# Four-layer graph network with multi-head attention over a dense adjacency matrix

A Trainium2 kernel in raw Bass, and a series of changes to it. Each change is traced through the code, then its result is given.

The kernel runs a graph convolution, a multi-head attention layer and further graph convolutions over 16 tiles of 128 nodes, keeping activations in `x` and a bf16 copy of the adjacency in `adj`. Operands are split into high and low fp16 halves; the scalar engine makes most high halves, and the vector engine and the pool engine make the low ones. The `sp` queue loads inputs and, from the second layer on, transposes each split tile into `xt` by DMA, from which the tensor engine's `project` reads. Attention runs in 8 groups of 16 steps through four-slot rings. Many buffers share bytes in `arena`, `ring_a`, `y` and `rho`, and counting semaphores such as `s_hi`, `s_lo`, `s_tc`, `s_norm` and `s_w` order the engines.

## The inputs

The reference program's inputs, by name, type and shape:

~~~text
x: float32 [2048, 256]
adj: float32 [2048, 2048]
L0_gnn_W: float32 [8, 256, 32]
L0_gnn_b: float32 [8, 32]
L1_gnn_W: float32 [256, 1024]
L1_gnn_a: float32 [4, 512, 1]
L2_gnn_W1: float32 [512, 256]
L2_gnn_b1: float32 [256]
L2_gnn_W2: float32 [512, 256]
L2_gnn_b2: float32 [256]
L3_gnn_W: float32 [256, 256]
~~~

## The kernel

This version passes the check below. Parts that the changes do not touch are left out, as marked.

~~~python
import math
from contextlib import ExitStack
import concourse.bass as bass
from concourse import mybir
def graph_stack(nc, x_in, xt_in, adj_in, w0_in, b0_in, w1_in, a_in, w2a_in, b1_in, w2b_in, b2_in, w3_in, out):
    F32, F16, BF16 = mybir.dt.float32, mybir.dt.float16, mybir.dt.bfloat16
    ALU, ACT, AX = mybir.AluOpType, mybir.ActivationFunctionType, mybir.AxisListType
    P = 128
    N, D = x_in.shape
    T = N // P
    H, A2 = a_in.shape[0], a_in.shape[1]
    K2 = D // P
    R = 4
    CH = 2 * R * P
    BANKS = CH // P
    SLOTS = 4
    GROUPS = (N // CH) * H
    STEPS = GROUPS * T
    PW = D + 2
    WS = 64.0
    LCAP = 6 * math.log(2.0)
    SLOPE = 0.01
    EPS = 1e-5
    AHEAD = 3
    WARM = 36
    FRONT = 192
    POOL_LOWS = 6
    NL = 16
    LW = N // (NL // 2)
    JH = T // 2
    FIRST_LOADS = (0, 2, 1, 3)
    ctx = ExitStack()
    with ctx:
        def sb(name, shape, dt):
            return ctx.enter_context(nc.sbuf_tensor(name, shape, dt))
        def sem(name):
            return ctx.enter_context(nc.semaphore(name))
        adj = sb("adj", [P, T, N], BF16)
        x = sb("x", [P, T, D], F32)
        arena = sb("arena", [P, 2 * T * H * PW // 2], F32)
        w0 = sb("w0", [P, 2, K2, D], F16)
        w1 = sb("w1", [P, 2, K2, H * D], F16)
        w2a = sb("w2a", [P, 2, K2, 2 * D], F16)
        w2b = sb("w2b", [P, 2, K2, 2 * D], F16)
        w3 = sb("w3", [P, 2, K2, D], F16)
        rho = sb("rho", [P, 2, CH], F32)
        ring_a = sb("ring_a", [P, SLOTS, CH], F32)
        ring_hl = sb("ring_hl", [P, SLOTS, 2, CH], F16)
        ident = sb("ident", [P, P], F16)
        ident_f = sb("ident_f", [P, P], F32)
        head_of = sb("head_of", [P, H], F32)
# ... lines 52 to 63 left out
        b12 = w0[:, :, :, :].rearrange("p a k f -> p (a k f)").bitcast(F32).rearrange("p (a f) -> p a f", a=2)
        warm = y[:, 0, 0:P // 2].bitcast(F16)
        neghalf = sb("neghalf", [P, T], F32)
        deg = sb("deg", [P, T], F32)
# ... lines 68 to 70 left out
        dis2w = sb("dis2w", [P, T], F32)
        wa = sb("wa", [P, K2, 2, H], F32)
        was = sb("was", [P, 2, K2, 2, H], F16)
        sd = sb("sd", [P, 2, H, T], F32)
        dall = sd[:, 1, :, :].rearrange("p h t -> p t h")
# ... lines 76 to 82 left out
        ps = ctx.enter_context(nc.psum_tensor("ps", [P, 8, 512], F32))
        s_dram = nc.dram_tensor("s_scratch", [H, N], F32, kind="Internal").ap()
        def part(base, words, dt, text, **kw):
            v = base[:, words[0]:words[1]]
            if dt is not F32:
                v = v.bitcast(dt)
            return v.rearrange(text, **kw) if text else v
        LOW, ROW = D, 2 * D + 8
        PSET = T * ROW // 2
        pset = [part(arena, (s * PSET, (s + 1) * PSET), F16, "p (t f) -> p t f", t=T) for s in range(2)]
        own = part(arena, (2 * PSET, 2 * PSET + T * D), F32, "p (t f) -> p t f", t=T)
        hid = part(arena, (2 * PSET + T * D, 2 * PSET + 2 * T * D), F32, "p (t f) -> p t f", t=T)
        STAGES = 4
        SW = JH * LW
        stage = part(arena, (PSET, PSET + STAGES * SW), F32, "p (s w) -> p s w", s=STAGES)
        w1f = part(arena, (PSET + STAGES * SW, PSET + STAGES * SW + K2 * H * D), F32, "p (k h f) -> p k h f", k=K2, h=H)
        o = PSET + STAGES * SW + K2 * H * D
        w1ff = w1f.rearrange("p k h f -> p k (h f)")
        xts = part(arena, (PSET + STAGES * SW, PSET + STAGES * SW + T * D), F32, "p (t c) -> p t c", t=T)
        abc = part(arena, (o, o + H * A2), F32, "p (h s f) -> p h s f", h=H, s=2)
        VW = T * H * PW // 2
        val = [part(arena, (s * VW, (s + 1) * VW), F16, "p (t h f) -> p t h f", t=T, h=H) for s in range(2)]
        a_flat = ring_a[:, :, :].rearrange("p a c -> p (a c)")
        bias0 = part(a_flat, (3 * CH, 3 * CH + D), F32, None)
        xs = part(a_flat, (0, R * D), F16, "p (s q f) -> p s q f", s=R, q=2)
        w0f = part(a_flat, (R * D, R * D + K2 * D), F32, "p (k f) -> p k f", k=K2)
        t_flat = total[:, :, :].rearrange("p r f -> p (r f)")
        w3f = part(t_flat, (0, K2 * D), F32, "p (k f) -> p k f", k=K2)
        r_flat = rho[:, :, :].rearrange("p a c -> p (a c)")
        w2f = part(t_flat, (0, 4 * D), F32, "p (s k f) -> p k s f", s=2, k=K2)
        SROWS = H * T
        srow = r_flat[0:SROWS, 0:P]
        prod = part(a_flat, (2 * CH, 2 * CH + H * D), F32, "p (h f) -> p h f", h=H)
        xg = part(y[:, :, :].rearrange("p a f -> p (a f)"), (0, BANKS * D), F16, "p (s q f) -> p s q f", s=BANKS, q=2)
        sd_bank = ps[:, 7, 0:2 * 2 * H * T].rearrange("p (t b c) -> p t b c", t=T, b=2)
        xt = ring_hl[:, :, :, :].rearrange("p a b c -> p (a b c)").rearrange("p (t c) -> p t c", t=T)
        ld_x = [sem(f"ld_x{i}") for i in range(R)]
        ld_xt = [sem(f"ld_xt{i}") for i in range(7)]
        ld_adj = [sem(f"ld_adj{i}") for i in range(STAGES)]
        ld_w0 = [sem(f"ld_w0{i}") for i in range(K2)]
        ld_w3, ld_w1, ld_w2a, ld_w2b, ld_a, ld_b, ld_b12 = (sem(n) for n in (
            "ld_w3", "ld_w1", "ld_w2a", "ld_w2b", "ld_a", "ld_b", "ld_b12"))
        s_cast, s_cast_act = sem("s_cast"), sem("s_cast_act")
        s_id0, s_id, s_one, s_nh = sem("s_id0"), sem("s_id"), sem("s_one"), sem("s_nh")
        s_wh, s_wl = sem("s_wh"), sem("s_wl")
        s_w0h, s_w0l = sem("s_w0h"), sem("s_w0l")
        s_wsc, s_wlh = sem("s_wsc"), sem("s_wlh")
        s_prod, s_wa, s_wah, s_was = sem("s_prod"), sem("s_wa"), sem("s_wah"), sem("s_was")
        s_xb = sem("s_xb")
        s_hi, s_lo = sem("s_hi"), sem("s_lo")
        s_warm = sem("s_warm")
        s_tc = [sem(f"s_tc{i}") for i in range(2)]
        s_accp, s_sump, s_vp = sem("s_accp"), sem("s_sump"), sem("s_vp")
        s_w, s_ph, s_c = sem("s_w"), sem("s_ph"), sem("s_c")
        s_acc, s_sum, s_half = sem("s_acc"), sem("s_sum"), sem("s_half")
        s_deg, s_degp, s_dis, s_disw = sem("s_deg"), sem("s_degp"), sem("s_dis"), sem("s_disw")
        s_u, s_v, s_h = sem("s_u"), sem("s_v"), sem("s_h")
        s_stat, s_aggr, s_ve, s_rstd, s_norm = (sem(n) for n in ("s_stat", "s_aggr", "s_ve", "s_rstd", "s_norm"))
        s_dmx, s_dmb, s_bias, s_shift, s_gam, s_ones = (sem(n) for n in (
            "s_dmx", "s_dmb", "s_bias", "s_shift", "s_gam", "s_ones"))
        s_ht, s_yh, s_yl = sem("s_ht"), sem("s_yh"), sem("s_yl")
        s_srow, s_sdl = sem("s_srow"), sem("s_sdl")
        s_idf, s_hs, s_turn, s_sr = sem("s_idf"), sem("s_hs"), sem("s_turn"), sem("s_sr")
        ld_rho = [sem(f"ld_rho{i}") for i in range(2)]
# ... lines 147 to 153 left out
        def tiles(eng, lo, hi, body):
            t = lo
            while t % R and t < hi:
                body(t, t % R)
                t += 1
            if hi - t > R:
                with eng.Fori(t // R, hi // R) as r:
                    for u in range(R):
                        body(r * R + u, u)
            else:
                for u in range(t, hi):
                    body(u, u % R)
        def groups(eng, body, after):
            body(0, 0, 0)
            with eng.Fori(0, H - 1) as c:
                body(c * 2 + 1, c, 1)
                body(c * 2 + 2, c + 1, 0)
            body(GROUPS - 1, H - 1, 1)
            after(GROUPS - 1)
        CHUNKS = [(0, 1), (1, 2), (2, 4), (4, 5), (5, 6)] + [(t, t + 2) for t in range(6, T, 2)]
        XT_LOADS = [(0, 1), (1, 2), (2, 4), (4, 6), (6, 8), (8, 12), (12, 16)]
        def xt_loaded(t):
            return ld_xt[next(n for n, (lo, hi) in enumerate(XT_LOADS) if lo <= t < hi)], 16
        def cast_done(n):
            if n < STAGES:
                return (s_cast_act if n % 2 else s_cast), n // 2 + 1
            return s_cast_act, n + 1 - STAGES // 2
        def cast_of(n):
            src = stage[:, n % STAGES, :].rearrange("p (j w) -> p j w", j=JH)
            return adj[:, (n % 2) * JH:(n % 2 + 1) * JH, (n // 2) * LW:(n // 2 + 1) * LW], src
        PLACES = {3: {5: [0], 6: [1, 2], 7: [3, 4], 8: [5, 6], **{t: [t - 2] for t in range(9, T)}},
                  4: {6: [0], 7: [1], 8: [2, 3], 9: [4], 10: [5], 11: [6, 7], 12: [8], 13: [9], 14: [10, 11], 15: [12]}}
        TAKES = {3: {5: [0], 6: [1, 2], 7: [3, 4], 8: [5, 6], **{t: [t - 2] for t in range(9, T)}},
                 4: {4: [0], 5: [1], 6: [2, 3], 7: [4], 9: [5], 10: [6, 7], 11: [8], 12: [9], 14: [10, 11], 15: [12]}}
        LEFT = {3: T - 2, 4: T - 3}
        TURN_OVER = T - 1
        WHOLE = (1, 3)
        def turned(k, t):
            return s_tc[t % 2], 16 * ((k - 1) * T // 2 + t // 2 + 1)
        def prep_bank(k, u):
            return ps[:, 4 + u, :]
        at = bass.ds
        w0r = w0_in.rearrange("(k p) h e -> p k (h e)", p=P)
        block = ctx.enter_context(nc.Block())
        @block.sync
        def _(sp):
            xr = x_in.rearrange("(t p) d -> p t d", p=P)
            for n, (lo, hi) in enumerate(XT_LOADS):
                if n != 1:
                    sp.dma_start(xts[:, lo:hi, :], xt_in[:, lo:hi, :]).then_inc(ld_xt[n], 16)
                if n == 0:
                    sp.dma_start(w0f[:, 1, :], w0r[:, 1, :]).then_inc(ld_w0[1], 16)
            adj_n = adj_in.rearrange("c h p w -> (c h) p w")
            def load_adj(n):
                if n >= STAGES:
                    sp.wait_ge(*cast_done(n - STAGES))
                sp.dma_start(stage[:, n % STAGES, :], adj_n[n]).then_inc(ld_adj[n % STAGES], 16)
            for n in FIRST_LOADS:
                load_adj(n)
            sp.dma_start(bias0, b0_in.rearrange("(a n) -> a n", a=1).partition_broadcast(P)).then_inc(ld_b, 16)
            def load_x(r):
                sp.dma_start(x[:, r * R:(r + 1) * R, :], xr[:, r * R:(r + 1) * R, :]).then_inc(ld_x[r], 16)
            load_x(0)
            load_adj(4)
            load_adj(5)
            load_x(1)
            load_adj(6)
            load_adj(7)
            sp.wait_ge(s_lo, T)
            sp.dma_start(w1f, w1_in.rearrange("(k p) (h f) -> p k h f", p=P, h=H)).then_inc(ld_w1, 16)
            sp.dma_start(abc.rearrange("p h s f -> p (h s f)"),
                         a_in.rearrange("h f a -> a (h f)").partition_broadcast(P)).then_inc(ld_a, 16)
            load_adj(8)
            load_adj(9)
            load_x(2)
            def turn(t):
                if t >= 2:
                    sp.wait_ge(*turned(1, t - 2))
                sp.wait_ge(s_lo, T + t + 1)
                sp.dma_start_transpose(xt[:, t, :].rearrange("p (c i) -> p c i", c=2 * K2),
                                       xg[:, t % BANKS, :, :].rearrange("p q f -> p (q f)")).then_inc(s_tc[t % 2], 16)
            for n in range(10, NL):
                load_adj(n)
                if n == 11:
                    load_x(3)
                turn(n - 10)
            for t in range(NL - 10, T):
                turn(t)
            sp.wait_ge(s_cap, 1)
            sp.dma_start(s_dram.rearrange("h (t p) -> (h t) p", p=P), srow).then_inc(s_srow, 16)
            sp.wait_ge(s_srow, 16)
            def load_rho(h, q):
                sp.dma_start(rho[:, q, :], s_dram[at(h, 1), q * CH:(q + 1) * CH].partition_broadcast(P))\
                  .then_inc(ld_rho[q], 16)
            load_rho(0, 0)
            load_rho(0, 1)
            sp.wait_ge(s_norm, T)
            sp.dma_start(part(t_flat, (0, 4 * D), F32, "p (c f) -> p c f", c=4),
                         w2a_in.rearrange("(c p) f -> p c f", p=P)).then_inc(ld_w2a, 16)
            sp.wait_ge(s_wl, 3)
            sp.dma_start(part(t_flat, (0, 4 * D), F32, "p (c f) -> p c f", c=4),
                         w2b_in.rearrange("(c p) f -> p c f", p=P)).then_inc(ld_w2b, 16)
            sp.wait_ge(s_wl, 4)
            sp.dma_start(w3f, w3_in.rearrange("(k p) f -> p k f", p=P)).then_inc(ld_w3, 16)
            with sp.Fori(1, H) as h:
                for q in range(2):
                    sp.wait_ge(s_a, h * (2 * T) + (q - 1) * T)
                    load_rho(h, q)
            for k in (2, 3, 4):
                if k > 2:
                    sp.wait_ge(s_w, k * T)
                for t in range(T):
                    if t >= 2:
                        sp.wait_ge(*turned(k, t - 2))
                    if k == 2 and t % R == 0:
                        if t // R < SLOTS - 1:
                            sp.wait_ge(s_mm, (GROUPS - 1) * (T - 1) + T - SLOTS + t // R + 1)
                        else:
                            sp.wait_ge(s_z, GROUPS * BANKS)
                    sp.wait_ge(s_lo, k * T + t + 1)
                    sp.dma_start_transpose(xt[:, t, :].rearrange("p (c i) -> p c i", c=2 * K2),
                                           xs[:, t % R, :, :].rearrange("p q f -> p (q f)")).then_inc(s_tc[t % 2], 16)
            def store(t, u):
                sp.wait_ge(s_norm, t + (3 * T + 1))
                sp.dma_start(out.rearrange("(t p) d -> t p d", p=P)[at(t, 1)].rearrange("a p d -> p (a d)"),
                             x[:, at(t, 1), :].rearrange("p a d -> p (a d)")).then_inc(s_out, 16)
            tiles(sp, 0, T, store)
            sp.wait_ge(s_out, 16 * T)
        LAST_BANKS = [*range(R, BANKS), *range(R)]
        prep_w = {0: w0, 2: w2a, 3: w2b, 4: w3}
        def tile_of(buf, t):
            return buf[:, at(t, 1), :].rearrange("p a f -> p (a f)")
        @block.scalar
        def _(act):
            act.dma_start(w0f[:, 0, :], w0r[:, 0, :]).then_inc(ld_w0[0], 16)
            act.dma_start(xts[:, 1:2, :], xt_in[:, 1:2, :]).then_inc(ld_xt[1], 16)
            def w0_hi(kk):
                act.wait_ge(ld_w0[kk], 16)
                nc.scalar.activation(w0[:, 0, kk, :], w0f[:, kk, :], ACT.Copy, scale=WS)\
                  .then_inc(s_wh if kk == K2 - 1 else s_w0h, 1)
            def split_hi(k, t, u, src, ready):
                ready(act)
                if k == 2 and t >= R:
                    act.wait_ge(*turned(2, t - R))
                nc.scalar.activation(xs[:, u, 0, :], tile_of(src, t), ACT.Copy).then_inc(s_hi, 1)
            def take_p(k, t, u):
                act.wait_ge(s_w, t + (k * T + 1))
                b = prep_bank(k, u)
                dst = pset[k % 2][:, at(t, 1), 0:D].rearrange("p a f -> p (a f)")
                src = b[:, D:2 * D] if k in (2, 3) else b[:, 0:D]
                if k == 4:
                    nc.scalar.activation(tile_of(own, t), src, ACT.Copy, scale=dis2w[:, at(t, 1)])
                nc.scalar.activation(dst, src, ACT.Copy, scale=disw[:, at(t, 1)] if k == 4 else 1 / WS)\
                  .then_inc(s_ph, 1)
            def joint(k, src, ready):
                for t in range(AHEAD, T + AHEAD + 1):
                    if t < T:
                        split_hi(k, t, t % R, src, lambda e: ready(e, t))
                    if t - AHEAD > 0:
                        take_p(k, t - AHEAD - 1, (t - AHEAD - 1) % R)
            def w1_hi(kk):
                act.wait_ge(ld_w1, 16)
                ins = nc.scalar.activation(w1[:, 0, kk, :], w1ff[:, kk, :], ACT.Copy, scale=WS)
                if kk == K2 - 1:
                    ins.then_inc(s_wh, 1)
            def turned_hi(lo, hi):
                act.wait_ge(*xt_loaded(lo))
                nc.scalar.activation(xt[:, lo:hi, 0:D], xts[:, lo:hi, :], ACT.Copy).then_inc(s_hi, hi - lo)
            turned_hi(*CHUNKS[0])
            w0_hi(0)
            w0_hi(1)
            turned_hi(*CHUNKS[1])
            turned_hi(*CHUNKS[2])
            turned_after = {0: CHUNKS[3:5], 1: CHUNKS[5:6], 2: CHUNKS[6:7], 3: CHUNKS[7:8]}
            for t in range(T):
                take_p(0, t, t % R)
                for chunk in turned_after.get(t, []):
                    turned_hi(*chunk)
            for n, bi in enumerate((b1_in, b2_in)):
                act.dma_start(b12[:, n, :], bi.rearrange("(a n) -> a n", a=1).partition_broadcast(P)).then_inc(ld_b12, 16)
            def cast_n(n):
                act.wait_ge(ld_adj[n % STAGES], (n // STAGES + 1) * 16)
                nc.scalar.activation(*cast_of(n), ACT.Copy).then_inc(s_cast_act, 1)
            def was_hi():
                act.wait_ge(s_wa, 4 * K2)
                nc.scalar.activation(was[:, 0], wa[:, :, :, :], ACT.Copy, scale=WS).then_inc(s_wah, 1)
            def gat_hi(t):
                act.wait_ge(s_norm, t + 1)
                if t >= BANKS:
                    act.wait_ge(*turned(1, t - BANKS))
                nc.scalar.activation(xg[:, t % BANKS, 0, :], x[:, t, :], ACT.Copy).then_inc(s_hi, 1)
            for n in (1, 3, 4, 5, 6, 7):
                cast_n(n)
            CAST = cast_n
            behind = {3: [(w1_hi, 0), (w1_hi, 1)], 11: [(was_hi,)]}
            for n in range(8, NL):
                behind.setdefault(n - 5, []).append((CAST, n))
            for t in range(T):
                gat_hi(t)
                for step, *n in behind.get(t, []):
                    step(*n)
            def rho_exp(h, q):
                act.wait_ge(ld_rho[q], (h + 1) * 16)
                nc.scalar.activation(rho[:, q, :], rho[:, q, :], ACT.Exp, scale=-(1 - SLOPE),
                                     bias=capv[:, :]).then_inc(s_rx, 1)
            def value_hi(t, u):
                for half in range(2):
                    held_back = isinstance(t, int) and t == R - 1 and half == 1
                    act.wait_ge(s_ht, t * 2 + (half + (4 if held_back else 1)))
                    nc.scalar.activation(
                        val[0][:, at(t, 1), 2 * half:2 * half + 2, 0:D].rearrange("p a h f -> p (a h) f"),
                        ps[:, 2 * u + half, :].rearrange("p (h f) -> p h f", h=2), ACT.Copy, scale=1 / WS)\
                      .then_inc(s_yh, 1)
            for t in range(R - 1):
                value_hi(t, t)
            act.wait_ge(s_turn, 1)
            nc.scalar.activation(srow, ps[0:SROWS, 7, 0:P], ACT.Copy).then_inc(s_sr, 1)
            tiles(act, R - 1, T - 2 * R, value_hi)
            act.wait_ge(s_bias, 2)
# ... lines 373 to 376 left out
            def exp_adj(p, h, q, jt):
                if not (isinstance(p, int) and p == 0 and jt < SLOTS):
                    act.wait_ge(s_al, p * T + (jt + 1 - SLOTS))
                act.wait_ge(s_shift, H)
                nc.scalar.activation(ring_a[:, jt % SLOTS, :], adj[:, jt, q * CH:(q + 1) * CH], ACT.Exp,
                                     bias=shift[:, at(h, 1), jt]).then_inc(s_e, 1)
            def att_hi(p, jt):
                act.wait_ge(s_a, p * T + (jt + 1))
                if jt > 3:
                    act.wait_ge(s_mm, p * (T - 1) + (jt - 3))
                elif isinstance(p, int) and p == 0:
                    act.wait_ge(s_ht, 2 * R * (jt + 1))
                elif jt == 3:
                    act.wait_ge(s_z, p * BANKS)
                else:
                    act.wait_ge(s_mm, p * (T - 1) + (jt - 2))
                nc.scalar.activation(ring_hl[:, jt % SLOTS, 0], ring_a[:, jt % SLOTS], ACT.Copy).then_inc(s_ah, 1)
            ahead = {T - 8: [(exp_adj, (0, 0, 0, 0)), (exp_adj, (0, 0, 0, 1))], T - 6: [(att_hi, (0, 0))],
                     T - 5: [(exp_adj, (0, 0, 0, 2))], T - 4: [(att_hi, (0, 1))], T - 3: [(exp_adj, (0, 0, 0, 3))],
                     T - 2: [(att_hi, (0, 2))]}
            for t in range(T - 2 * R, T):
                value_hi(t, t % R)
                for step, which in ahead.get(t, []):
                    step(*which)
            def scale_attention(p):
                for b in range(BANKS):
                    act.wait_ge(s_rd, p * BANKS + (b + 1))
                    nc.scalar.activation(y[:, b, :], ps[:, b, 0:D], ACT.Copy, scale=rden[:, b:b + 1]).then_inc(s_ev, 1)
            def group(p, h, q):
                first = isinstance(p, int) and p == 0
                for jt in range(T):
# ... lines 408 to 420 left out
                    if jt == T - 1 and isinstance(p, int) and p == GROUPS - 1:
                        act.wait_ge(s_al, STEPS - SLOTS + 1)
                        for t in range(AHEAD):
                            split_hi(2, t, t, x, lambda e: e.wait_ge(s_norm, t + (T + 1)))
            groups(act, group, lambda p: att_hi(p, T - 1))
            joint(2, x, lambda e, t: e.wait_ge(s_norm, t + (T + 1)))
            for k in (3, 4):
                tiles(act, 0, T, lambda t, u: take_p(k, t, u))
        @block.tensor
        def _(pe):
            TERMS = [(0, 0), (0, 1), (1, 0)]
            def project(k, t, u):
                if k == 0 and isinstance(t, int) and t == 0:
                    pe.wait_ge(s_w0l, 1)
                if k > 0:
                    pe.wait_ge(*turned(k, t))
                else:
                    pe.wait_ge(s_lo, t + 1)
                if k == 2 and t < R:
                    pe.wait_ge(s_ev, BANKS * (GROUPS - 1) + 1 + t)
                elif k > 1 or (k == 0 and t >= R):
                    pe.wait_ge(s_c, t + (k * T + 1 - R))
                xtt = tile_of(xt, t)
                bank = prep_bank(k, u)
                def xpart(a, kk):
                    return xtt[:, (a * K2 + kk) * P:(a * K2 + kk + 1) * P]
                steps = [(a, b, kk) for kk in range(K2) for a, b in TERMS]
                if k == 1:
                    for a, kk in ((0, 0), (1, 0), (0, 1), (1, 1)):
                        parts = 2 - a
                        ins = nc.tensor.matmul(sd_bank[:, t, 0:parts, :], xpart(a, kk),
                                               was[:, 0:parts, kk, :, :].rearrange("p b s h -> p b (s h)"),
                                               start=(a + kk == 0), stop=(a + kk == 2))
                    ins.then_inc(s_w, 1)
                    return
                w = prep_w[k]
                width = w.shape[3]
                for n, (a, b, kk) in enumerate(steps):
                    if k == 0 and isinstance(t, int) and t == 0 and n == len(TERMS):
                        pe.wait_ge(s_wl, 1)
                    ins = nc.tensor.matmul(bank[:, 0:width], xpart(a, kk), w[:, b, kk, :],
                                           start=(n == 0), stop=(n == len(steps) - 1))
# ... lines 463 to 498 left out
            def last_tile():
                pe.wait_ge(s_sum, 4 * T - R)
                for b, lo, hi, done in ((R - 1, 0, FRONT, s_accp), (R, FRONT, D, s_acc)):
                    for j in range(T):
                        lhs = adj[:, j, (T - 1) * P:T * P]
                        for half, first in ((0, j == 0), (1, False)):
                            ins = nc.tensor.matmul(ps[:, b, lo:hi], lhs,
                                                   pset[0][:, j, LOW * half + lo:LOW * half + hi],
                                                   start=first, stop=(half == 1 and j == T - 1))
                    ins.then_inc(done, 1)
            def rest(a, knext, ready):
                k = (0, 2, 3, 4)[a]
                def one(t, u):
                    pe.wait_ge(s_sum, t + (a * T - R + 1))
                    for j in range(T):
                        if j % JH == 0:
                            ready(t, u, j // JH)
                        for n in PLACES[knext].get(t, []) if knext in PLACES and j == T - 2 else []:
                            project(knext, n, n % R)
                        agg_step(a, k, t, u, j, j == T - 1)
# ... lines 519 to 528 left out
            def tail(k, a):
                group0(a, k, range(0, 5))
                each = (T - 2 - 5) // (T - LEFT[k])
                for n, t in enumerate(range(LEFT[k], T)):
                    project(k, t, t % R)
                    group0(a, k, range(5 + each * n, 5 + each * (n + 1) if t < T - 1 else T - 2))
                group0(a, k, range(T - 2, T))
# ... lines 536 to 548 left out
            def cast_ready(t, u, half):
                pe.wait_ge(s_cast_act, t + (half + 1 - u % 2 - STAGES // 2))
            rest(0, None, cast_ready)
            def values_half(t, u, half):
                xtt = tile_of(xt, t)
                if not (isinstance(t, int) and t < R):
                    pe.wait_ge(s_yl, t * 2 + (half + 1 - 2 * R))
                steps = [(a, b, kk) for kk in range(K2) for a, b in TERMS]
                for n, (a, b, kk) in enumerate(steps):
                    ins = nc.tensor.matmul(ps[:, 2 * u + half, :], xtt[:, (a * K2 + kk) * P:(a * K2 + kk + 1) * P],
                                           w1[:, b, kk, half * 512:(half + 1) * 512],
                                           start=(n == 0), stop=(n == len(steps) - 1))
                ins.then_inc(s_ht, 1)
            def values(t, u):
                for half in range(2):
                    values_half(t, u, half)
            pe.wait_ge(s_wl, 2)
            pe.wait_ge(s_was, 1)
            shares = [range(0, 3), range(3, 6), range(6, 9), range(9, 11), range(11, 13), range(13, 15)]
# ... lines 568 to 614 left out
            group(GROUPS - 1, H - 1, 1)
            pe.wait_ge(s_wl, 5)
            def attention_read(j):
                if j == 0:
                    pe.wait_ge(s_ev, BANKS * GROUPS)
# ... lines 620 to 626 left out
        def _(dve):
            def cast_n(n):
                dve.wait_ge(ld_adj[n % STAGES], (n // STAGES + 1) * 16)
                nc.vector.tensor_copy(*cast_of(n)).then_inc(s_cast, 1)
            def split_lo(k, t, u, src):
                dve.wait_ge(s_hi, t + (k * T + 1))
                nc.vector.tensor_sub(xs[:, u, 1, :], tile_of(src, t), xs[:, u, 0, :]).then_inc(s_lo, 1)
            def take(k, t, u):
                b = prep_bank(k, u)
# ... lines 636 to 645 left out
            def hold(s, value):
                dve.wait_ge(s, value)
                nc.vector.memset(held[:, :], 0.0)
            def statistics(l, slot):
                nc.vector.bn_stats(stat[:, slot, :], x[:, l - T, :]).then_inc(s_stat, 1)
                hold(s_stat, l + 1)
                nc.vector.bn_aggr(mv[:, slot, :], stat[:, slot, :]).then_inc(s_aggr, 1)
            def normalise(l, slot, xt_, src):
                dve.wait_ge(s_rstd, l + 1)
                nc.vector.tensor_scalar(xt_, src, mv[:, slot, 0:1], rstd[:, slot:slot + 1],
                                        ALU.subtract, ALU.mult).then_inc(s_norm, 1)
            def stages(a, k, t, u):
                q, l = t + a * T, t + (a - 2) * T
# ... lines 659 to 679 left out
                def relu():
                    dve.wait_ge(s_sum, q + 1)
                    if a == 1:
                        nc.vector.tensor_scalar(ht_, ht_, 0.0, None, ALU.max).then_inc(s_h, 1)
                    elif a == 2:
                        nc.vector.scalar_tensor_tensor(ot, ot, 0.0, ht_, op0=ALU.max, op1=ALU.add).then_inc(s_u, 1)
                def residual():
                    if a == 2:
                        dve.wait_ge(s_u, t + 1)
                    else:
                        dve.wait_ge(s_sum, q + 1)
                    nc.vector.scalar_tensor_tensor(tot, ot, 0.0, xt_, op0=ALU.max, op1=ALU.add).then_inc(s_v, 1)
                def stats():
                    if a == 0:
                        dve.wait_ge(s_sum, q + 1)
                    else:
                        dve.wait_ge(s_v, l + 1)
                    nc.vector.bn_stats(stat[:, u, :], tot).then_inc(s_stat, 1)
                def aggregate_stats():
                    hold(s_stat, q + 1)
                    nc.vector.bn_aggr(mv[:, u, :], stat[:, u, :]).then_inc(s_aggr, 1)
# ... lines 701 to 708 left out
                def split():
                    if t < R:
                        dve.wait_ge(*turned(k - 1, t + T - R))
                    else:
                        dve.wait_ge(*turned(k, t - R))
                    if a == 1:
                        dve.wait_ge(s_h, t + 1)
                        nc.vector.tensor_scalar(xs[:, u, 0, :], ht_, 0.0, None, ALU.max).then_inc(s_hi, 1)
                    else:
                        nc.vector.tensor_scalar(xs[:, u, 0, :], tot, mv[:, u, 0:1], rstd[:, u:u + 1],
                                                ALU.subtract, ALU.mult).then_inc(s_hi, 1)
                if k in (3, 4):
                    late_.append(split)
# ... lines 722 to 756 left out
                def one(t, u):
                    early, late_ = stages(a, k, t, u)[0], stages(a, k, t - 1, (u - 1) % R)[1]
                    if isinstance(t, int) and t == R:
                        late_ = []
                    if isinstance(t, int) and t in fill:
                        late_ += fill[t]
                    for n in range(max(len(early), len(late_))):
                        for st in early[n:n + 1] + late_[n:n + 1]:
                            st()
# ... lines 766 to 793 left out
            def sum_products(n):
                dve.wait_ge(s_prod, n + 1)
                heads = slice(2 * (n % 2), 2 * (n % 2) + 2)
                nc.vector.reduce_sum(wa[:, n // 4, n // 2 % 2, heads], prod[:, heads], axis=AX.X).then_inc(s_wa, 1)
            def turned_lo(lo, hi):
                dve.wait_ge(s_hi, hi)
                nc.vector.tensor_sub(xt[:, lo:hi, D:2 * D], xts[:, lo:hi, :], xt[:, lo:hi, 0:D]).then_inc(s_lo, hi - lo)
            def turned_hi(lo, hi):
                dve.wait_ge(s_hi, lo)
                dve.wait_ge(*xt_loaded(lo))
                nc.vector.tensor_copy(xt[:, lo:hi, 0:D], xts[:, lo:hi, :]).then_inc(s_hi, hi - lo)
            turned_lo(*CHUNKS[0])
            for kk, hi_made, lo_made in ((0, s_w0h, s_w0l), (1, s_wh, s_wl)):
# ... lines 807 to 813 left out
            for t in range(T):
# ... lines 815 to 820 left out
                if t in turned_after:
                    turned_hi(*CHUNKS[turned_after[t]])
            def weight_lo(n, buf, src, halves=range(K2)):
                dve.wait_ge(s_wh, n + 1)
                for kk in halves:
                    ins = nc.vector.scalar_tensor_tensor(buf[:, 1, kk, :], src[:, kk], WS, buf[:, 0, kk, :],
                                                         op0=ALU.mult, op1=ALU.subtract)
                if kk == K2 - 1:
                    ins.then_inc(s_wl, 1)
            def was_lo():
                dve.wait_ge(s_wah, 1)
                nc.vector.scalar_tensor_tensor(was[:, 1], wa[:, :, :, :], WS, was[:, 0],
                                               op0=ALU.mult, op1=ALU.subtract).then_inc(s_was, 1)
# ... lines 834 to 841 left out
            def value_lo(t, u):
                for half in range(2):
                    dve.wait_ge(s_yh, t * 2 + (half + 1))
                    hi, lo = (val[s][:, at(t, 1), 2 * half:2 * half + 2, 0:D].rearrange("p a h f -> p (a h) f")
                              for s in range(2))
                    nc.vector.scalar_tensor_tensor(lo, ps[:, 2 * u + half, :].rearrange("p (h f) -> p h f", h=2),
                                                   1 / WS, hi, op0=ALU.mult, op1=ALU.subtract).then_inc(s_yl, 1)
# ... lines 849 to 878 left out
            def weights(p, h, q, jt):
                if jt == 0:
                    dve.wait_ge(s_rx, p + 1)
                dve.wait_ge(s_e, p * T + (jt + 1))
                a = ring_a[:, jt % SLOTS, :]
                nc.vector.scalar_tensor_tensor(a, rho[:, q, :], gam[:, at(h, 1), jt], a, op0=ALU.max, op1=ALU.mult)\
                  .then_inc(s_a, 1)
            def att_lo(p, jt):
                dve.wait_ge(s_ah, p * T + (jt + 1))
                nc.vector.tensor_sub(ring_hl[:, jt % SLOTS, 1], ring_a[:, jt % SLOTS], ring_hl[:, jt % SLOTS, 0])\
                  .then_inc(s_al, 1)
# ... lines 890 to 892 left out
            for t in range(T - 2 * R, T):
                value_lo(t, t % R)
                for step, which in ahead.get(t, []):
                    step(*which)
            def invert_sums(p, banks):
                for b in banks:
                    dve.wait_ge(s_z, p * BANKS + (b + 1))
                    nc.vector.reciprocal(rden[:, b:b + 1], ps[:, b, D:D + 1]).then_inc(s_rd, 1)
# ... lines 901 to 913 left out
            def chunk_statistics(q, it):
                if it == 0:
                    dve.wait_ge(s_add, 32 * (GROUPS - 1))
                if it == BANKS:
                    dve.wait_ge(s_ev, BANKS * GROUPS)
                statistics(T + it, it % R)
            def chunk_normalise(it):
                normalise(T + it, it % R, x[:, it, :], x[:, it, :])
# ... lines 922 to 938 left out
            def end(p):
                att_lo(p, T - 1)
                chunk_normalise(BANKS - 2)
                chunk_statistics(0, BANKS - 1)
                take_attention(p, 1, LAST_BANKS)
            groups(dve, group, end)
            dve.wait_ge(ld_b12, 32)
            for t in range(T):
# ... lines 947 to 951 left out
                if t == 0:
                    dve.wait_ge(s_lo, 2 * T + POOL_LOWS)
                if t + POOL_LOWS < T:
                    split_lo(2, t + POOL_LOWS, (t + POOL_LOWS) % R, x)
# ... lines 956 to 962 left out
        def _(pool):
# ... lines 964 to 981 left out
            pool.wait_ge(s_nh, 3)
            pool.wait_ge(s_lo, CHUNKS[5][0])
            for lo, hi in CHUNKS[5:]:
                pool.wait_ge(s_hi, hi)
                nc.gpsimd.tensor_sub(xt[:, lo:hi, D:2 * D], xts[:, lo:hi, :], xt[:, lo:hi, 0:D]).then_inc(s_lo, hi - lo)
            pool.wait_ge(ld_b, 16)
            def add_b0(t):
                pool.wait_ge(ld_x[t // R], 16)
                nc.gpsimd.tensor_tensor(x[:, t, :], x[:, t, :], bias0, ALU.add).then_inc(s_xb, 1)
            for t in range(2 * R):
                add_b0(t)
            def product(n):
                if n == 0:
                    pool.wait_ge(ld_w1, 16)
                    pool.wait_ge(ld_a, 16)
                heads = slice(2 * (n % 2), 2 * (n % 2) + 2)
                if n >= 2:
                    pool.wait_ge(s_wa, n - 1)
                nc.gpsimd.tensor_tensor(prod[:, heads], w1f[:, n // 4, heads], abc[:, heads, n // 2 % 2, :], ALU.mult)\
                  .then_inc(s_prod, 1)
            def inv_std(l, slot):
                pool.wait_ge(s_aggr, l + 1)
                nc.gpsimd.tensor_tensor(veps[:, slot:slot + 1], mv[:, slot, 1:2], epsv[:, :], ALU.add).then_inc(s_ve, 1)
                pool.wait_ge(s_ve, l + 1)
                nc.gpsimd.tensor_tensor(rstd[:, slot:slot + 1], veps[:, slot:slot + 1], neghalf[:, 0:1], ALU.pow)\
                  .then_inc(s_rstd, 1)
            def prep_lo(k, t, u, src):
                pool.wait_ge(s_hi, t + (k * T + 1))
                to = xg[:, t % BANKS] if k == 1 else xs[:, u]
                nc.gpsimd.tensor_sub(to[:, 1, :], tile_of(src, t), to[:, 0, :]).then_inc(s_lo, 1)
            for t in range(T + 2):
                if t < T:
                    inv_std(t, t % R)
                if t >= 2:
                    prep_lo(1, t - 2, (t - 2) % R, x)
                if 0 <= t - 3 < 4 * K2:
                    product(t - 3)
                if 2 * R <= t + 2 < T:
                    add_b0(t + 2)
            pool.wait_ge(s_dmx, 1)
            nc.gpsimd.partition_all_reduce(dmb[:, :], dmx[:, :], P, bass.bass_isa.ReduceOp.max).then_inc(s_dmb, 1)
            pool.wait_ge(s_deg, T)
            nc.gpsimd.tensor_scalar(degp[:, :], deg[:, :], 1.0, None, ALU.add).then_inc(s_degp, 1)
            pool.wait_ge(s_degp, 1)
            nc.gpsimd.tensor_tensor(dis[:, :], degp[:, :], neghalf[:, :], ALU.pow).then_inc(s_dis, 1)
            pool.wait_ge(s_dis, 1)
            nc.gpsimd.tensor_scalar(disw[:, :], dis[:, :], 1 / WS, None, ALU.mult).then_inc(s_disw, 1)
            pool.wait_ge(s_disw, 1)
            nc.gpsimd.tensor_tensor(dis2w[:, :], disw[:, :], dis[:, :], ALU.mult).then_inc(s_disw, 1)
            def later_weight(n, buf, src, loaded):
                pool.wait_ge(loaded, 16)
                nc.gpsimd.tensor_scalar(src, src, WS, None, ALU.mult).then_inc(s_wsc, 1)
                pool.wait_ge(s_wsc, n - 1)
                for kk in range(K2):
                    hi, lo = buf[:, 0, kk, :], buf[:, 1, kk, :]
                    if n < 4:
                        hi, lo = (v.rearrange("p (s f) -> p s f", s=2) for v in (hi, lo))
                    nc.gpsimd.tensor_copy(hi, src[:, kk]).then_inc(s_wlh, 1)
                    pool.wait_ge(s_wlh, (n - 2) * K2 + kk + 1)
                    ins = nc.gpsimd.tensor_sub(lo, src[:, kk], hi)
                ins.then_inc(s_wl, 1)
            later_weight(2, w2a, w2f, ld_w2a)
            later_weight(3, w2b, w2f, ld_w2b)
            later_weight(4, w3, w3f, ld_w3)
            for p in range(GROUPS - 1):
                for half in range(2):
# ... lines 1048 to 1053 left out
            for t in range(POOL_LOWS):
                if t == R - 1:
                    inv_std(T + BANKS - 1, R - 1)
                prep_lo(2, t, t % R, x)
            tiles(pool, T + BANKS, 2 * T, inv_std)
            tiles(pool, 0, T, lambda t, u: prep_lo(3, t, u, hid))
            def norm_and_last_lo(t, u):
                inv_std(t + 2 * T, u)
                prep_lo(4, t, u, x)
            tiles(pool, 0, T, norm_and_last_lo)
            tiles(pool, 3 * T, 4 * T, inv_std)
_ORDER = ["x", "adj", "L0_gnn_W", "L0_gnn_b", "L1_gnn_W", "L1_gnn_a", "L2_gnn_W1", "L2_gnn_b1", "L2_gnn_W2",
          "L2_gnn_b2", "L3_gnn_W"]
def kernel(**inputs):
# ... lines 1068 to 1082 left out
    for k in (_ORDER[0], "x_turned", *_ORDER[1:]):
        a = np.ascontiguousarray(host[k])
        arrays[f"in_{k}"] = a
        args.append(nc.dram_tensor(f"in_{k}", a.shape, _mybir.dt.from_np(a.dtype), kind="ExternalInput").ap())
    args.append(nc.dram_tensor("out_x", host["x"].shape, _mybir.dt.float32, kind="ExternalOutput").ap())
    graph_stack(nc, *args)
    r = run_bass_kernel_spmd(nc, [arrays], core_ids=[0])
    return r.results[0]["out_x"]
~~~

## The check

Each version is built for the chip and then run in the instruction-level simulator with its race detector on. The run must end, and the outputs must be finite and agree with the reference within bounds. A version can fail by a data race (a PSUM bank conflict among them), a semaphore race, a deadlock, NaN or inf, wrong values, a read of memory that it has not written, or a refusal by the build. The simulator fills memory that was never written with NaN and refuses most reads of bytes that still belong to an earlier tile.

## Change 1, to the kernel above

~~~diff
--- before.py
+++ after.py
@@ -232,13 +232,6 @@
                 sp.wait_ge(s_lo, T + t + 1)
                 sp.dma_start_transpose(xt[:, t, :].rearrange("p (c i) -> p c i", c=2 * K2),
                                        xg[:, t % BANKS, :, :].rearrange("p q f -> p (q f)")).then_inc(s_tc[t % 2], 16)
-            for n in range(10, NL):
-                load_adj(n)
-                if n == 11:
-                    load_x(3)
-                turn(n - 10)
-            for t in range(NL - 10, T):
-                turn(t)
             sp.wait_ge(s_cap, 1)
             sp.dma_start(s_dram.rearrange("h (t p) -> (h t) p", p=P), srow).then_inc(s_srow, 16)
             sp.wait_ge(s_srow, 16)
@@ -247,14 +240,6 @@
                   .then_inc(ld_rho[q], 16)
             load_rho(0, 0)
             load_rho(0, 1)
-            sp.wait_ge(s_norm, T)
-            sp.dma_start(part(t_flat, (0, 4 * D), F32, "p (c f) -> p c f", c=4),
-                         w2a_in.rearrange("(c p) f -> p c f", p=P)).then_inc(ld_w2a, 16)
-            sp.wait_ge(s_wl, 3)
-            sp.dma_start(part(t_flat, (0, 4 * D), F32, "p (c f) -> p c f", c=4),
-                         w2b_in.rearrange("(c p) f -> p c f", p=P)).then_inc(ld_w2b, 16)
-            sp.wait_ge(s_wl, 4)
-            sp.dma_start(w3f, w3_in.rearrange("(k p) f -> p k f", p=P)).then_inc(ld_w3, 16)
             with sp.Fori(1, H) as h:
                 for q in range(2):
                     sp.wait_ge(s_a, h * (2 * T) + (q - 1) * T)
@@ -285,8 +270,9 @@
             return buf[:, at(t, 1), :].rearrange("p a f -> p (a f)")
         @block.scalar
         def _(act):
-            act.dma_start(w0f[:, 0, :], w0r[:, 0, :]).then_inc(ld_w0[0], 16)
-            act.dma_start(xts[:, 1:2, :], xt_in[:, 1:2, :]).then_inc(ld_xt[1], 16)
+            w0r = w0_in.rearrange("(k p) h e -> p k (h e)", p=P)
+            for kk in range(K2):
+                act.dma_start(w0f[:, kk, :], w0r[:, kk, :]).then_inc(ld_w0[kk], 16)
             def w0_hi(kk):
                 act.wait_ge(ld_w0[kk], 16)
                 nc.scalar.activation(w0[:, 0, kk, :], w0f[:, kk, :], ACT.Copy, scale=WS)\
@@ -322,13 +308,13 @@
             turned_hi(*CHUNKS[0])
             w0_hi(0)
             w0_hi(1)
-            turned_hi(*CHUNKS[1])
-            turned_hi(*CHUNKS[2])
-            turned_after = {0: CHUNKS[3:5], 1: CHUNKS[5:6], 2: CHUNKS[6:7], 3: CHUNKS[7:8]}
+            for chunk in CHUNKS[1:6]:
+                turned_hi(*chunk)
+            turned_after = {0: 6, 1: 7, 3: 8, 5: 9}
             for t in range(T):
                 take_p(0, t, t % R)
-                for chunk in turned_after.get(t, []):
-                    turned_hi(*chunk)
+                if t in turned_after:
+                    turned_hi(*CHUNKS[turned_after[t]])
             for n, bi in enumerate((b1_in, b2_in)):
                 act.dma_start(b12[:, n, :], bi.rearrange("(a n) -> a n", a=1).partition_broadcast(P)).then_inc(ld_b12, 16)
             def cast_n(n):
~~~

The change deletes several `sp` loads and the `k` = 1 transposes, issues both `w0f` loads on the scalar queue in place of the `xts[:, 1:2, :]` load, and reorders the scalar `turned_hi` calls. Two things are to be checked: whether every remaining wait on `s_tc`, `ld_adj`, `ld_x[3]` and the later-weight semaphores can be met, and whether `xts[:, 1:2, :]` is loaded and `ld_xt[1]` raised before `turned_hi` needs them.

`gat_hi(8)` waits for `s_tc[0]` at 16, and with `turn` never called no `k` = 1 transpose raises it. `load_adj(10)` to `load_adj(15)`, `load_x(3)` and the later-weight loads are gone as well. `xts[:, 1:2, :]` is skipped by `if n != 1` and has lost its load on `act`, so `turned_hi(*CHUNKS[1])` would wait on `ld_xt[1]` for ever. All these faults act at waits further down the streams.

Ahead of every one of them stands `w0f`. After its n = 0 load `sp` still issues `sp.dma_start(w0f[:, 1, :], w0r[:, 1, :]).then_inc(ld_w0[1], 16)`. The new scalar loop issues the same slice at kk = 1 as its second instruction. Neither queue waits first.

The Trainium skill's page "DMA: Bandwidth & Descriptors" leaves only a waited completion semaphore to order two DMAs, so these two writes into `ring_a` bytes are unordered. A chip is exposed too: `ld_w0[1]` collects 32 while `w0_hi(1)` waits for 16, and eight engines that finish both copies reach 16 while the other eight have landed nothing.

Verdict: it fails with a data race.

Result: the version failed with a data race.

~~~text
RaceCondition: Single-core race (core 0)
WRITE(ring_a) without proper synchronization with prior op WRITE(ring_a) that updates ld_w01 to 16, but this WRITE only waited on ld_w01 >= 0. Both are SDMA packets (numbered per (queue, engine) ring, over the whole run, in the order their producers registered them): prior is packets on HWDGE queue of SP (qSPDynamicHW) engines 0,1,2,3,4,5,6,7,8,9,10,11,12,13,14,15 (#1 on engine 0); current is packets on HWDGE queue of Activation (qActDynamicHW) engines 0,1,2,3,4,5,6,7,8,9,10,11,12,13,14,15 (#1 on engine 0): different DMA queues, and nothing but a waited semaphore orders packets across queues.  [cut]
[cut]
~~~

## Change 2, to the kernel above

~~~diff
--- before.py
+++ after.py
@@ -23,6 +23,7 @@
     EPS = 1e-5
     AHEAD = 3
     WARM = 36
+    TURNS = 4
     FRONT = 192
     POOL_LOWS = 6
     NL = 16
@@ -113,11 +114,12 @@
         SROWS = H * T
         srow = r_flat[0:SROWS, 0:P]
         prod = part(a_flat, (2 * CH, 2 * CH + H * D), F32, "p (h f) -> p h f", h=H)
-        xg = part(y[:, :, :].rearrange("p a f -> p (a f)"), (0, BANKS * D), F16, "p (s q f) -> p s q f", s=BANKS, q=2)
+        xg = [part(v, (0, BANKS * D), F16, "p (s q f) -> p s q f", s=BANKS, q=2)
+              for v in (y[:, :, :].rearrange("p a f -> p (a f)"), r_flat)]
         sd_bank = ps[:, 7, 0:2 * 2 * H * T].rearrange("p (t b c) -> p t b c", t=T, b=2)
         xt = ring_hl[:, :, :, :].rearrange("p a b c -> p (a b c)").rearrange("p (t c) -> p t c", t=T)
         ld_x = [sem(f"ld_x{i}") for i in range(R)]
-        ld_xt = [sem(f"ld_xt{i}") for i in range(7)]
+        ld_xt = [sem(f"ld_xt{i}") for i in range(6)]
         ld_adj = [sem(f"ld_adj{i}") for i in range(STAGES)]
         ld_w0 = [sem(f"ld_w0{i}") for i in range(K2)]
         ld_w3, ld_w1, ld_w2a, ld_w2b, ld_a, ld_b, ld_b12 = (sem(n) for n in (
@@ -131,7 +133,7 @@
         s_xb = sem("s_xb")
         s_hi, s_lo = sem("s_hi"), sem("s_lo")
         s_warm = sem("s_warm")
-        s_tc = [sem(f"s_tc{i}") for i in range(2)]
+        s_tc = [sem(f"s_tc{i}") for i in range(TURNS)]
         s_accp, s_sump, s_vp = sem("s_accp"), sem("s_sump"), sem("s_vp")
         s_w, s_ph, s_c = sem("s_w"), sem("s_ph"), sem("s_c")
         s_acc, s_sum, s_half = sem("s_acc"), sem("s_sum"), sem("s_half")
@@ -171,7 +173,7 @@
             body(GROUPS - 1, H - 1, 1)
             after(GROUPS - 1)
         CHUNKS = [(0, 1), (1, 2), (2, 4), (4, 5), (5, 6)] + [(t, t + 2) for t in range(6, T, 2)]
-        XT_LOADS = [(0, 1), (1, 2), (2, 4), (4, 6), (6, 8), (8, 12), (12, 16)]
+        XT_LOADS = [(0, 1), (1, 2), (2, 4), (4, 8), (8, 12), (12, 16)]
         def xt_loaded(t):
             return ld_xt[next(n for n, (lo, hi) in enumerate(XT_LOADS) if lo <= t < hi)], 16
         def cast_done(n):
@@ -189,7 +191,7 @@
         TURN_OVER = T - 1
         WHOLE = (1, 3)
         def turned(k, t):
-            return s_tc[t % 2], 16 * ((k - 1) * T // 2 + t // 2 + 1)
+            return s_tc[t % TURNS], 16 * (((k - 1) * T + t) // TURNS + 1)
         def prep_bank(k, u):
             return ps[:, 4 + u, :]
         at = bass.ds
@@ -208,6 +210,7 @@
                 if n >= STAGES:
                     sp.wait_ge(*cast_done(n - STAGES))
                 sp.dma_start(stage[:, n % STAGES, :], adj_n[n]).then_inc(ld_adj[n % STAGES], 16)
+            sp.wait_ge(*xt_loaded(4))
             for n in FIRST_LOADS:
                 load_adj(n)
             sp.dma_start(bias0, b0_in.rearrange("(a n) -> a n", a=1).partition_broadcast(P)).then_inc(ld_b, 16)
@@ -226,19 +229,17 @@
             load_adj(8)
             load_adj(9)
             load_x(2)
-            def turn(t):
-                if t >= 2:
-                    sp.wait_ge(*turned(1, t - 2))
-                sp.wait_ge(s_lo, T + t + 1)
-                sp.dma_start_transpose(xt[:, t, :].rearrange("p (c i) -> p c i", c=2 * K2),
-                                       xg[:, t % BANKS, :, :].rearrange("p q f -> p (q f)")).then_inc(s_tc[t % 2], 16)
             for n in range(10, NL):
                 load_adj(n)
                 if n == 11:
                     load_x(3)
-                turn(n - 10)
-            for t in range(NL - 10, T):
-                turn(t)
+            for t in range(T):
+                if t >= TURNS:
+                    sp.wait_ge(*turned(1, t - TURNS))
+                sp.wait_ge(s_lo, T + t + 1)
+                sp.dma_start_transpose(xt[:, t, :].rearrange("p (c i) -> p c i", c=2 * K2),
+                                       xg[t // BANKS][:, t % BANKS, :, :].rearrange("p q f -> p (q f)"))\
+                  .then_inc(s_tc[t % TURNS], 16)
             sp.wait_ge(s_cap, 1)
             sp.dma_start(s_dram.rearrange("h (t p) -> (h t) p", p=P), srow).then_inc(s_srow, 16)
             sp.wait_ge(s_srow, 16)
@@ -263,8 +264,8 @@
                 if k > 2:
                     sp.wait_ge(s_w, k * T)
                 for t in range(T):
-                    if t >= 2:
-                        sp.wait_ge(*turned(k, t - 2))
+                    if t >= TURNS:
+                        sp.wait_ge(*turned(k, t - TURNS))
                     if k == 2 and t % R == 0:
                         if t // R < SLOTS - 1:
                             sp.wait_ge(s_mm, (GROUPS - 1) * (T - 1) + T - SLOTS + t // R + 1)
@@ -272,7 +273,8 @@
                             sp.wait_ge(s_z, GROUPS * BANKS)
                     sp.wait_ge(s_lo, k * T + t + 1)
                     sp.dma_start_transpose(xt[:, t, :].rearrange("p (c i) -> p c i", c=2 * K2),
-                                           xs[:, t % R, :, :].rearrange("p q f -> p (q f)")).then_inc(s_tc[t % 2], 16)
+                                           xs[:, t % R, :, :].rearrange("p q f -> p (q f)"))\
+                      .then_inc(s_tc[t % TURNS], 16)
             def store(t, u):
                 sp.wait_ge(s_norm, t + (3 * T + 1))
                 sp.dma_start(out.rearrange("(t p) d -> t p d", p=P)[at(t, 1)].rearrange("a p d -> p (a d)"),
@@ -339,9 +341,7 @@
                 nc.scalar.activation(was[:, 0], wa[:, :, :, :], ACT.Copy, scale=WS).then_inc(s_wah, 1)
             def gat_hi(t):
                 act.wait_ge(s_norm, t + 1)
-                if t >= BANKS:
-                    act.wait_ge(*turned(1, t - BANKS))
-                nc.scalar.activation(xg[:, t % BANKS, 0, :], x[:, t, :], ACT.Copy).then_inc(s_hi, 1)
+                nc.scalar.activation(xg[t // BANKS][:, t % BANKS, 0, :], x[:, t, :], ACT.Copy).then_inc(s_hi, 1)
             for n in (1, 3, 4, 5, 6, 7):
                 cast_n(n)
             CAST = cast_n
@@ -1007,13 +1007,14 @@
                   .then_inc(s_rstd, 1)
             def prep_lo(k, t, u, src):
                 pool.wait_ge(s_hi, t + (k * T + 1))
-                to = xg[:, t % BANKS] if k == 1 else xs[:, u]
+                to = xg[t // BANKS][:, t % BANKS] if k == 1 else xs[:, u]
                 nc.gpsimd.tensor_sub(to[:, 1, :], tile_of(src, t), to[:, 0, :]).then_inc(s_lo, 1)
-            for t in range(T + 2):
+            for t in range(T + 1):
                 if t < T:
                     inv_std(t, t % R)
-                if t >= 2:
-                    prep_lo(1, t - 2, (t - 2) % R, x)
+                for n in (t - 2,) if t < 9 else (7, 8) if t == 9 else (t - 1,):
+                    if n >= 0:
+                        prep_lo(1, n, n % R, x)
                 if 0 <= t - 3 < 4 * K2:
                     product(t - 3)
                 if 2 * R <= t + 2 < T:
~~~

The change spreads transposes over four `s_tc` semaphores, gives `xg` a second buffer in `r_flat`, merges two `xts` loads, and reorders `sp` and pool work. Two things are to be checked: whether every use of `xg[1]` is finished before `srow` or `load_rho` overwrites those `rho` bytes, and whether each `turned(k, t)` count with `TURNS` transposes in flight proves that tile's own transpose complete.

`xg[1]` has 8 slots of 256 words, all 2048 words of `rho`. `gat_hi` and `prep_lo` fill it for tiles 8 to 15, and each transpose reads its slot behind `sp.wait_ge(s_lo, T + t + 1)`. The first overwriter, the `srow` copy, stands behind `act.wait_ge(s_turn, 1)` and takes 64 rows from bank 7: four heads by sixteen tiles. Tile t's scores come from `project(1, t)`, behind `pe.wait_ge(*turned(1, t))`. The kernel above passes with that wait untouched, so it covers all sixteen tiles and their transposes. `load_rho` stands behind the wait on `s_srow`, raised by the DMA that reads those rows. On `sp` the transposes now follow the last adjacency loads, and these wait only for casts up to `cast_n(11)`; `act` reaches that cast behind `gat_hi(6)`, and `gat_hi` no longer waits for a transpose. The pool engine still makes the low halves in the order 0 to 15.

Tile t and tile t - 4 share a semaphore, and `sp` waits for `turned(k, t - TURNS)` before issuing t, so one transpose per semaphore is in flight. `turned(1, 15)` asks `s_tc[3]` for 64, `turned(2, 3)` for 80. Layers 3 and 4 start after `s_w` at `k * T`, past every earlier `project`. Layer 2 needs `s_lo` at 33, hence `split_hi(2, 0)`, which follows the `s_turn` wait in the scalar stream.

Verdict: it passes the check.

Result: the version passed the check.

## Change 3, on top of change 2

~~~diff
--- before.py
+++ after.py
@@ -201,6 +201,8 @@
         def _(sp):
             xr = x_in.rearrange("(t p) d -> p t d", p=P)
             for n, (lo, hi) in enumerate(XT_LOADS):
+                if n == 4:
+                    sp.wait_ge(*xt_loaded(2))
                 if n != 1:
                     sp.dma_start(xts[:, lo:hi, :], xt_in[:, lo:hi, :]).then_inc(ld_xt[n], 16)
                 if n == 0:
~~~

The change makes `sp` wait on `xt_loaded(2)` before it issues the fifth entry of `XT_LOADS`. Two things are to be checked: whether the load that raises the semaphore of `xt_loaded(2)` is issued ahead of the wait and depends on nothing behind it, and whether every consumer of the delayed `xts` tiles waits on its own `ld_xt` entry before it reads.

`XT_LOADS` has six entries in the version it starts from, and `xt_loaded(2)` finds entry 2, `(2, 4)`, so the wait is for `ld_xt[2]` at 16. `sp` issues that load at n = 2 and the load of tiles 4 to 7 at n = 3; the wait stands at n = 4. Everything `sp` has issued by then, including the `w0f` half at n = 0, goes out with no wait before it. The DMA writes `xts` from DRAM and finishes with no engine's help, so the wait is met and n = 4 and n = 5 follow.

The delayed tiles are 8 to 15, in loads `(8, 12)` and `(12, 16)`. Chunks `(8, 10)` and `(10, 12)` lie inside the first, `(12, 14)` and `(14, 16)` inside the second. Both `turned_hi` functions, scalar and vector, wait on `xt_loaded(lo)` before reading, which names the load that holds the whole chunk. The pool engine's subtraction over `CHUNKS[5:]` waits for `s_hi` at `hi`, which the high copy of that chunk raises. A later arrival only holds these readers back.

Verdict: it passes the check.

Result: the version passed the check.

## Change 4, to the kernel above

This one passes the check and is taken as given; later changes start from it.

~~~diff
--- before.py
+++ after.py
@@ -199,6 +199,8 @@
         def _(sp):
             xr = x_in.rearrange("(t p) d -> p t d", p=P)
             for n, (lo, hi) in enumerate(XT_LOADS):
+                if n == 4:
+                    sp.wait_ge(*xt_loaded(2))
                 if n != 1:
                     sp.dma_start(xts[:, lo:hi, :], xt_in[:, lo:hi, :]).then_inc(ld_xt[n], 16)
                 if n == 0:
@@ -208,6 +210,7 @@
                 if n >= STAGES:
                     sp.wait_ge(*cast_done(n - STAGES))
                 sp.dma_start(stage[:, n % STAGES, :], adj_n[n]).then_inc(ld_adj[n % STAGES], 16)
+            sp.wait_ge(*xt_loaded(4))
             for n in FIRST_LOADS:
                 load_adj(n)
             sp.dma_start(bias0, b0_in.rearrange("(a n) -> a n", a=1).partition_broadcast(P)).then_inc(ld_b, 16)
~~~

## Change 5, on top of change 4

~~~diff
--- before.py
+++ after.py
@@ -210,7 +210,6 @@
                 if n >= STAGES:
                     sp.wait_ge(*cast_done(n - STAGES))
                 sp.dma_start(stage[:, n % STAGES, :], adj_n[n]).then_inc(ld_adj[n % STAGES], 16)
-            sp.wait_ge(*xt_loaded(4))
             for n in FIRST_LOADS:
                 load_adj(n)
             sp.dma_start(bias0, b0_in.rearrange("(a n) -> a n", a=1).partition_broadcast(P)).then_inc(ld_b, 16)
~~~

The change removes the `sp` wait on `xt_loaded(4)` that stood before the first `load_adj` calls. Two things are to be checked: whether the `stage` slots written by `load_adj` share no bytes with `xts` while its loads or readers are in flight, and whether every reader of `xts` and `stage` waits on its own `ld_xt` or `ld_adj` semaphore rather than relying on that order.

With T = 16 and `ROW` = 520, `PSET` is 4160 words. `stage` is four slots of `SW` = 8 * 256 = 2048 words, so it covers `arena` words 4160 to 12351. `xts` starts at `PSET + STAGES * SW` = 12352 and runs for 16 * 256 words, to 16447. The last `stage` word is one below the first `xts` word, so `load_adj(0)`, `load_adj(2)`, `load_adj(1)` and `load_adj(3)` may land while any `xts` load or reader is active.

Both `turned_hi` functions wait on `xt_loaded(lo)`, and each chunk lies inside one load: `(4, 5)` and `(5, 6)` in `(4, 6)`, for instance, whose semaphore is the one `sp` no longer waits on. The low subtractions wait for `s_hi` at `hi`, which comes after the chunk's high copy. On the `stage` side, scalar and vector `cast_n` wait for `ld_adj[n % STAGES]` at `(n // STAGES + 1) * 16`, and a slot is reloaded only after `cast_done(n - STAGES)`. No reader leaned on the order the removed wait gave, and removing a wait adds nothing to block on.

Verdict: it passes the check.

Result: the version passed the check.
